# A change to a kernel

A Trainium2 kernel in raw Bass. Each change is traced through the code before it is run; then its result is given, and at the end why.

## The inputs

From the reference program:

~~~python
kernel_name = 'mk_hybrid_d1_jaxref_r8_f778f1'
~~~

The reference program's inputs, by name, type and shape:

~~~text
L0_attn_a_x: float32 [1, 1024, 256]
L0_attn_a_Win: float32 [12320, 256]
L0_attn_a_Wout: float32 [256, 2048]
L0_attn_a_A_log: float32 [32]
L0_attn_a_dt_bias: float32 [32]
L0_attn_a_conv_w_x: float32 [32, 64, 4]
L0_attn_a_conv_w_b: float32 [32, 128, 4]
L0_attn_a_conv_w_c: float32 [32, 128, 4]
L0_attn_b_in_proj_w: float32 [256, 1344]
L0_attn_b_conv_w: float32 [768, 4]
L0_attn_b_conv_b: float32 [768]
L0_attn_b_A_log: float32 [64]
L0_attn_b_D: float32 [64]
L0_attn_b_dt_bias: float32 [64]
L0_attn_b_norm_w: float32 [512]
L0_attn_b_out_proj_w: float32 [512, 256]
L0_ffn_wa: float32 [256, 16]
L0_ffn_rg: float32 [16, 256, 128]
L0_ffn_rgb: float32 [16, 128]
L0_ffn_rw1: float32 [16, 256, 128]
L0_ffn_rb1: float32 [16, 128]
L0_ffn_rw2: float32 [16, 128, 256]
L0_ffn_rb2: float32 [16, 256]
L0_ffn_sg: float32 [2, 256, 128]
L0_ffn_sgb: float32 [2, 128]
L0_ffn_sw1: float32 [2, 256, 128]
L0_ffn_sb1: float32 [2, 128]
L0_ffn_sw2: float32 [2, 128, 256]
L0_ffn_sb2: float32 [2, 256]
~~~

## The kernel

This version passes the check below. Parts that the changes do not touch are left out, as marked.

~~~python
from contextlib import ExitStack
import numpy as np
import concourse.bass as bass
from concourse import mybir
from concourse.alu_op_type import AluOpType as ALU
ACT = mybir.ActivationFunctionType
F32 = mybir.dt.float32
F32R = mybir.dt.float32r
F16 = mybir.dt.float16
BF16 = mybir.dt.bfloat16
I32 = mybir.dt.int32
AX_X = mybir.AxisListType.X
P = 128
T, D = 1024, 256
NC = T // P
KD = D // P
TAPS = 4
NS = 128
BANK = 512
# ... lines 20 to 23 left out
HB, PB = 64, 8
# ... lines 25 to 28 left out
SUB = P // 2
# ... lines 30 to 39 left out
E, F, SH = 16, 128, 2
# ... lines 41 to 43 left out
CHOICES = 2
LISTS = CHOICES * NC
BLOCKS = (CHOICES * T - E) // P + E
LISTED = BLOCKS + 1
PADS = 6
RING = 4
GROUPED = 4
DENSE = CHOICES * T // P
UPS = 8
SETTLED = E - 1
# ... lines 54 to 69 stand in the diff
    return ap[:, c * P:(c + 1) * P]
BUSY_NORM = ((12, 4, 4, 0), (5, 5, 5, 0), (45, 5, 5, 0), (5, 5, 5, 0))
BUSY_NARROW = (4, 2, 6, 2)
# ... lines 73 to 76 left out
    def wait_ge(self, sem, value):
        if value > self.reached.get(sem.name, 0):
            self.engine.wait_ge(sem, value)
            self.reached[sem.name] = value
# ... lines 81 to 156 left out
PLACE_FROM = {("ln", 2, 0): 0, "cumhT": 2}
def places():
    at, had, place, ahead = 0, {}, {}, {}
    for u in FILLED:
        at = PLACE_FROM.get(u, at) % 4
        place[u], ahead[u], had[at] = at, had.get(at), u
        at += 1
    return place, ahead
PLACE, AHEAD = places()
# ... lines 166 to 170 left out
TILE_E = [PAIRS * TILES_A, PAIRS * TILES_A + 2 * SH + 2 + 2 * XT]
# ... lines 172 to 176 left out
LIGHT_B = (1, 2, 3, 4, 5)
# ... lines 178 to 192 left out
    for base in TILE_E:
# ... lines 194 to 199 left out
    for row in ROWS:
# ... lines 201 to 207 left out
                   "hi3", "lo0", "lo1", "lo2", "lo"]}
DECAY_POOL = ["u", "um1", "err", "sum", "corr", "dt", "a", "floor", "quant", "hi", "lo", "dtl", "wd0", "wd", "dec",
              "elo2a", "elo2"]
# ... lines 211 to 217 stand in the diff
def n_decay(side, name):
    return (len(DECAY_DVE["a"]) if side == "b" else 0) + DECAY_DVE[side].index(name) + 1
def n_decay_pool(name):
# ... lines 221 to 223 left out
def n_router(n, name):
    return len(ROUTER) * n + ROUTER.index(name) + 1
PLACES = [(p, half) for half in range(2) for p in range(SH)]
STEPS = PLACES
# ... lines 228 to 234 stand in the diff
 wb0 cb nw dskip ci_st ci0 ci1 ci2 mv0 mv1 mv2
 const zero ln_stat ln_mean ln_eps ln_rstd ln_v ln_hi unit proj dve_done act_done hi split narrow
 tap0 tap term light silu z decay decay_act expo expo_sel expd ud state square sq_sum nrm normed decay_pool nar_zero ln_bias
 tables pads biasT biasT_s owned owned_s ringw0 ringw1 ringw2 ringw3 ringw4 ringw5 ringw6 ringw7 gelu hid down router res x_sh x_y x_out ranked marked listed
 blk_t blk_ht blk_up blk_gelu blk_hid blk_dn blk_y blk_o blk_r blk_w
 bconst cw_half fixed pad piece masked masked_p y_zero gated_hi gated_lo wo_hi wo_lo out_split heads ud_b st_half tile_y y_out squared gates rms x_b x_a x_s out_lo x_lo sq_acc sq""".split()
def hybrid_block(nc, io):
    with ExitStack() as ctx:
        def sb(name, shape, dtype=F32):
            return ctx.enter_context(nc.sbuf_tensor(name, shape, dtype))
        sem = Sems(nc, ctx, SEMS)
# ... lines 246 to 248 left out
        ident = sb("ident", [P, P])
        tri = sb("tri", [P, P])
        ones = sb("ones", [P, P])
        revidx = sb("revidx", [P, E])
        neghalf = sb("neghalf", [P, 2 * NC])
        wa_e = sb("wa_e", [P, KD, E])
        gb = sb("gb", [P, EXPERTS])
# ... lines 256 to 262 stand in the diff
        bn6 = sb("bn6", [P, NC, 6])
        bn2 = sb("bn2", [P, NC, 2])
        rstd = sb("rstd", [P, NC])
        eps_rstd = sb("eps_rstd", [P, NC])
        nbias = sb("nbias", [P, NC])
        bcast = [sb(f"bcast{i}", [P, T])[:, :] for i in range(4)]
        narrow_rows = bcast[3]
# ... lines 270 to 275 left out
        psum = ctx.enter_context(nc.psum_tensor("psum", [P, 8 * BANK], F32))
# ... lines 277 to 282 left out
        arena = sb("arena", [P, ARENA])
        def lay_out(**sizes):
            at, out = 0, {}
# ... lines 286 to 310 left out
        term_a = v[:, NC // 2:NC, :].rearrange("p c d -> p (c d)")
        def term_of(j, i):
# ... lines 313 to 319 stand in the diff
        assert EXPERTS * WORDS + KD * STRETCH + 2 * F + D + 2 * F == 18944
        w_e = G_["w"].rearrange("p (s n) -> p s n", s=EXPERTS)
        aff, key = (G_[n].rearrange("p (e c) -> p e c", c=NC) for n in ("aff", "key"))
        S_e = G_["S"].rearrange("p (e c) -> p e c", c=NC)
        one = G_["one"].rearrange("p (k e c) -> p k e c", k=CHOICES, c=NC)
# ... lines 325 to 332 stand in the diff
        token, result = G_["token"].bitcast(I32), G_["result"].bitcast(I32)
        counted, done_a, done_b = (G_[n].rearrange("p (i e) -> p i e", i=2) for n in ("nb", "pa", "pb"))
        gate_e = G_["yT"][:, STRETCH:STRETCH + 3 * BANK].rearrange("p (r t) -> p r t", r=3)
        hid_e = G_["yT"][:, STRETCH - 2 * BANK:STRETCH].rearrange("p (r t) -> p r t", r=2)
        bias_rows, b2_rows = G_["rows"][0:EXPERTS, 0:2 * F], G_["rows"][0:EXPERTS, 2 * F:2 * F + D]
        gathered = bcast[0].rearrange("p (r d) -> p r d", r=RING)
        given = bcast[1].rearrange("p (r d) -> p r d", r=RING)
        hT_e = G_["hT"].rearrange("p (k t) -> p k t", k=KD)
        yT_e = G_["yT"].rearrange("p (k t) -> p k t", k=KD)
        gate_b, hid_b = (G_[n].rearrange("p (r n) -> p r n", r=2) for n in ("gate_b", "hid_b"))
# ... lines 343 to 396 left out
        def bank_of(unit):
            at = 4 + PLACE[unit]
            return psum[:, at * BANK:(at + 1) * BANK]
# ... lines 400 to 406 stand in the diff
        turn_bank = psum[:, 7 * BANK:8 * BANK]
        ranks = rank_bank[:, 0:NC * E].rearrange("p (c e) -> p e c", e=E)
        counts = rank_bank[:, NC * E:(NC + 1) * E]
        def result_rows(k, q):
            at = k * T + 2 * q * P
            return scratch_y[at:at + 2 * P, :].rearrange("(c p) d -> p c d", c=2)
# ... lines 413 to 422 left out
        def sync_program(sp):
# ... lines 424 to 469 left out
            def load_experts(name, first, last):
                i = first - SH if first >= SH else E
                es = slice(i, i + last - first)
                for k in range(KD):
                    for g, up in enumerate(("wg", "wu")):
                        at = (2 * k + g) * F
                        load(name, w_e[:, first:last, at:at + F], io[up][es, :, k, :].rearrange("e p f -> p e f"))
                load(name, w_e[:, first:last, 2 * KD * F:WORDS], io["wd"][es].rearrange("e f d -> f e d"))
            def first_experts(n):
                if n == 0:
# ... lines 480 to 486 left out
                    on.wait_ge(sem["dve_done"], N_DVE["F", PAIRS - 1, 1])
# ... lines 488 to 494 left out
            def experts(n):
# ... lines 496 to 507 left out
                for r in range(RING):
                    on.wait_ge(sem[f"sct{r}"], 16 * n_given(n, DENSE - 1, r))
                for q in range(NC // 2):
                    load(f"yl{q}", y_e[:, 0, 2 * q:2 * q + 2, :], result_rows(0, q))
            def copy_weights(n):
                done = BLOCKS * n
                on.wait_ge(sem["router"], n_router(n, "at_w"))
# ... lines 515 to 523 left out
                        on.wait_ge(sem["blk_ht"], DENSE * n + j - RING + 1)
# ... lines 525 to 531 left out
                on.wait_ge(sem["down"], len(STEPS))
# ... lines 533 to 584 left out
        def tensor_program(pe):
# ... lines 586 to 605 left out
            def layer_norm(k, q):
                bank = open_bank(("ln", k, q))
                if k == 2:
                    on.wait_ge(sem["x_sh"], NC // 2)
                keep_busy(bank, BUSY_NORM[k][q])
                for c in (2 * q, 2 * q + 1):
                    on.wait_ge(sem["ln_v"], NC * k + c + 1)
                    on.wait_ge(sem["ident"], 16)
                    for i in range(KD):
                        at = (c % 2) * KD + i
# ... lines 616 to 624 left out
            def narrow_half(k, units, n, half):
# ... lines 626 to 630 left out
                for o, (q, (i, j)) in enumerate((q, p) for q in range(KD) for p in PRODUCTS):
                    at = (i * KD + q) * HB
# ... lines 633 to 669 left out
            def first_layer():
# ... lines 671 to 722 left out
                def project_out(units):
                    for unit in units:
# ... lines 725 to 729 left out
                        _, g, q, dh = unit
# ... lines 731 to 737 left out
                def last_split_out():
# ... lines 739 to 742 left out
                    for i in range(GROUP):
                        for c in range(NC):
                            for n, (iw, ih) in enumerate(PRODUCTS):
                                m = pe.matmul(psum[:, c * D:(c + 1) * D],
                                              gated_parts(i)[:, ih, c // 4, c % 4 * P:(c % 4 + 1) * P],
                                              split_down[:, i, iw], start=(i == 0 and c % 2 == 0 and n == 0), stop=False,
                                              skip_group_check=True)
                    m.then_inc(sem["out_split"], 1)
                def last_out(i):
                    j = PAIRS - GROUP + i
                    on.wait_ge(sem["dve_done"], N_DVE["F", j, 1])
# ... lines 754 to 803 left out
            def experts(n):
                k, first = 2 * n + 1, TILE_E[n]
                def up(s, parts=(0, 1)):
                    p, half = STEPS[s]
                    if s >= 2:
                        on.wait_ge(sem["hid"], len(STEPS) * n + s - 1)
                    elif n == 0:
                        on.wait_ge(sem["x_s"], 2 * s + 2)
                    else:
                        on.wait_ge(sem["y_out"], 2 * XT)
                        on.wait_ge(sem["rms"], 1)
                    for part in parts:
                        product(wide_of(s)[:, part * BANK:(part + 1) * BANK], first + 2 * p + part, half, k)
                def out_cols(c):
                    return psum[:, 4 * BANK + c * D:4 * BANK + (c + 1) * D]
                def down(s, chunks=range(NC // 2)):
                    p, half = STEPS[s]
                    on.wait_ge(sem["hid"], len(STEPS) * n + s + 1)
                    on.wait_ge(sem["act_done"], N_ACT["narT", n])
                    on.wait_ge(sem["dve_done"], N_DVE["nar1", n])
                    if half == 1:
                        on.wait_ge(sem["router"], n_router(n, "result"))
# ... lines 826 to 830 left out
                    if i == NC // 2 - 1:
                        m.then_inc(sem["down"], 1)
                def rank():
                    on.wait_ge(sem["tables"], N_TABLES)
                    on.wait_ge(sem["router"], n_router(n, "mask"))
                    for s in range(1, NC + 1):
                        at = (NC - s) * E
                        pe.matmul(rank_bank[:, 0:(NC + 1) * E], ones16[:, :], mask16[:, at:at + (NC + 1) * E],
                                  start=(s == 1), stop=False, skip_group_check=True)
                    pe.matmul(rank_bank[:, 0:NC * E], tri16[:, :], mask, start=False, stop=True,
                              skip_group_check=True).then_inc(sem["ranked"], 1)
# ... lines 842 to 851 stand in the diff
                    on.wait_ge(sem["ub"], 16)
                    for i, columns in enumerate((gb, ub)):
                        m = pe.transpose(turn_bank[0:EXPERTS, i * F:(i + 1) * F], columns[:, :], ident[:, :])
                    m.then_inc(sem["biasT"], 1)
                def own_biases():
                    on.wait_ge(sem["router"], n_router(n, "whose"))
                    on.wait_ge(sem["hid"], len(STEPS) * (n + 1))
                    on.wait_ge(sem["b2"], 16 * (n + 1))
                    for g in range(2):
                        pe.matmul(own_bank[:, g * LISTED:(g + 1) * LISTED], bias_rows[0:E, g * F:(g + 1) * F],
                                  whose[0:E, :], start=True, stop=True, skip_group_check=True)
                    for k2 in range(KD):
                        m = pe.matmul(own_bank[:, (2 + k2) * LISTED:(3 + k2) * LISTED], chunk(b2_rows, k2), whose,
                                      start=True, stop=True, skip_group_check=True)
                    m.then_inc(sem["owned"], 1)
                def turn_in(i):
# ... lines 868 to 876 stand in the diff
                    done = BLOCKS * n
                    slot_w, bank = ring_up[:, j % UPS, :], up_banks[j % 2]
                    on.wait_ge(sem[f"ringw{j % UPS}"], 16 * n_ringed(n, j))
                    on.wait_ge(sem["blk_ht"], DENSE * n + min(j + 1, DENSE))
                    on.wait_ge(sem["pads"], PADS * (n + 1))
                    if j >= 2:
                        on.wait_ge(sem["blk_hid"], done + j - 1)
                    for g in range(2):
                        for i in range(KD):
                            m = pe.matmul(bank[:, g * F:(g + 1) * F], slot_w[:, (2 * i + g) * F:(2 * i + g + 1) * F],
                                          hT_e[:, i, bass.ds(at, P)], start=(i == 0), stop=(i == KD - 1),
                                          skip_group_check=True)
                    m.then_inc(sem["blk_up"], 1)
                def block_down(j):
                    done = BLOCKS * n
                    slot_w = ring_down[:, j % RING, :]
# ... lines 893 to 902 stand in the diff
                    on.wait_ge(sem["blk_y"], BLOCKS * n + i + SETTLED + 1)
                    on.wait_ge(sem["x_sh"], NC // 2 * (n + 1))
                    on.wait_ge(sem["blk_r"], DENSE * n + i)
                    for dh in range(KD):
                        m = pe.transpose(row_bank[:, dh * P:(dh + 1) * P], yT_e[:, dh, i * P:(i + 1) * P], ident[:, :])
                    m.then_inc(sem["blk_o"], 1)
                head(E, k, narrow_units(n), 2 * n + 1, lambda: up(0))
                up(1)
                turn_biases()
                down(0)
# ... lines 913 to 921 stand in the diff
                for j in range(BLOCKS + 2):
                    if j < BLOCKS:
                        if j % GROUPED == 0:
                            at = block_values(at_s, mybir.EngineType.PE, j, 0, DENSE * P,
                                              "a place in the sorted rows, capped at their end")
# ... lines 927 to 941 stand in the diff
                    if n == BESIDE:
                        on.wait_ge(sem["dve_done"], N_DVE["ln", 2, 3])
                        on.wait_ge(sem["act_done"], N_ACT["dt1", "b"])
                    elif not before:
                        on.wait_ge(sem["blk_y"], BLOCKS)
                        on.wait_ge(sem["blk_r"], DENSE)
# ... lines 948 to 977 left out
                def add_states(c):
                    on.wait_ge(sem["ud_b"], c + 1)
                    on.wait_ge(sem["act_done"], N_ACT["Bs", 1])
                    for n in (2 * c, 2 * c + 1):
                        if n < STATES:
                            rs = slice(n % 2 * SUB, (n % 2 + 1) * SUB)
                            bank = open_bank(("add", n))
                            pe.matmul(bank, chunk(B["Bs"], c)[rs], ud_b[rs, c % 2, :], start=True, stop=True).then_inc(
# ... lines 986 to 1104 left out
        def scalar_program(act):
# ... lines 1106 to 1160 left out
            def first_layer():
# ... lines 1162 to 1218 left out
                def gated_hi(j):
                    on.wait_ge(sem["dve_done"], N_DVE["F", j, 1])
# ... lines 1221 to 1305 left out
            def expert_weights(n, p):
                first, slot = TILE_E[n], w_e[:, p]
# ... lines 1308 to 1311 left out
            def experts(n):
                k, first = 2 * n + 1, TILE_E[n]
                def gelu(s):
# ... lines 1315 to 1317 left out
                    if s >= 3:
                        on.wait_ge(sem["hid"], len(STEPS) * n + s - 2)
                    act.activation(gate_e[:, s % 3, :], wide_of(s)[:, 0:BANK], ACT.Gelu,
                                   bias=gb[:, E + p:E + p + 1]).then_inc(sem["gelu"], 1)
                def block_gelu(j):
                    done = BLOCKS * n
                    on.wait_ge(sem["blk_up"], done + j + 1)
                    if j >= 2:
                        on.wait_ge(sem["blk_hid"], done + j - 1)
                    act.activation(gate_b[:, j % 2, :], up_banks[j % 2][:, 0:F], ACT.Gelu,
                                   bias=owned[:, 0, j:j + 1]).then_inc(sem["blk_gelu"], 1)
# ... lines 1329 to 1335 stand in the diff
                    on.wait_ge(sem["biasT"], n + 1)
                    act.copy(bias_rows, turn_bank[0:EXPERTS, 0:2 * F]).then_inc(sem["biasT_s"], 1)
# ... lines 1338 to 1341 left out
                act.activation(aff, bank_of(unit)[:, 0:NC * E].rearrange("p (c e) -> p e c", c=NC), ACT.Exp,
# ... lines 1343 to 1348 left out
                act.copy(G_["own"], own_bank).then_inc(sem["owned_s"], 1)
                on.wait_ge(sem["owned_s"], n + 1)
                on.wait_ge(sem["router"], n_router(n, "at_s"))
                for j in range(BLOCKS + 1):
                    if j < BLOCKS:
                        block_gelu(j)
                    if j >= 1:
                        if (j - 1) % GROUPED == 0:
                            at = block_values(at_s, mybir.EngineType.Activation, j - 1, 0, DENSE * P,
                                              "a place in the sorted rows, capped at their end")
                        block_out(j - 1, at[(j - 1) % GROUPED])
                for r in range(RING):
                    on.wait_ge(sem[f"sct{r}"], 16 * n_given(n, DENSE - 1, r))
                for q in range(NC // 2):
                    act.dma_start(y_e[:, 1, 2 * q:2 * q + 2, :], result_rows(1, q)).then_inc(sem[f"yl{q}"], 16)
            def second_layer():
# ... lines 1365 to 1367 left out
                def first_tap(i):
# ... lines 1369 to 1375 left out
                    if i in LIGHT_B:
                        far, place = TAPS - 1, LIGHT_B.index(i)
                        if place >= TERMS_B:
                            on.wait_ge(sem["light"], n_light_b(LIGHT_B[place - TERMS_B]))
# ... lines 1380 to 1486 left out
        def vector_program(dve):
# ... lines 1488 to 1519 left out
            def add_out(units):
                for unit in units:
# ... lines 1522 to 1527 left out
                    _, g, q, dh = unit
# ... lines 1529 to 1603 left out
            def first_layer():
# ... lines 1605 to 1629 left out
                def mask(j, g, q):
# ... lines 1631 to 1739 left out
            def experts(n):
                k, first = 2 * n + 1, TILE_E[n]
                def hidden(s):
                    p, half = STEPS[s]
                    on.wait_ge(sem["proj"], n_proj(first + 2 * p + 1, half))
                    on.wait_ge(sem["gelu"], len(STEPS) * n + s + 1)
                    on.wait_ge(sem["ub"], 16)
                    if s >= 2:
                        on.wait_ge(sem["down"], len(STEPS) * n + s - 1)
# ... lines 1749 to 1755 left out
                def after(name):
                    on.wait_ge(sem["router"], n_router(n, name))
                def first_best(i, tag):
                    dve.tensor_reduce(best[:, i], by_chunk(aff), AX_X, ALU.min).then_inc(sem["router"], 1)
                    after("max" + tag)
                    dve.tensor_tensor(key, aff, over_e(best[:, i]), ALU.is_equal).then_inc(sem["router"], 1)
# ... lines 1762 to 1764 left out
                                      ALU.mult).then_inc(sem["router"], 1)
                    after("key" + tag)
                    dve.tensor_reduce(G_["km"], by_chunk(key), AX_X, ALU.max).then_inc(sem["router"], 1)
                    after("km" + tag)
                    dve.tensor_tensor(one[:, i], key, over_e(G_["km"]), ALU.is_equal).then_inc(sem["router"], 1)
                    after("one" + tag)
                def route_first():
                    on.wait_ge(sem["act_done"], N_ACT["narT", n])
                    dve.tensor_scalar(aff, aff, 1.0, FARTHEST, ALU.add, ALU.min).then_inc(sem["router"], 1)
# ... lines 1774 to 1776 left out
                                             op1=ALU.add).then_inc(sem["router"], 1)
# ... lines 1778 to 1782 left out
                                      ALU.add).then_inc(sem["router"], 1)
                def shares():
                    dve.reciprocal(G_["best"], G_["best"]).then_inc(sem["router"], 1)
                    after("each")
                    dve.tensor_tensor(G_["den"], best[:, 0], best[:, 1], ALU.add).then_inc(sem["router"], 1)
                    after("sum")
                    dve.reciprocal(G_["den"], G_["den"]).then_inc(sem["router"], 1)
                    after("share")
                    dve.tensor_tensor(share, best, G_["den"].unsqueeze(1).to_broadcast([P, CHOICES, NC]),
                                      ALU.mult).then_inc(sem["router"], 1)
                def places():
                    def at(ap, back=0):
                        return ap[:, :, 8 - back:8 - back + E]
                    on.wait_ge(sem["ranked"], n + 1)
                    dve.tensor_copy(counted[:, 1, 8:8 + E], counts).then_inc(sem["router"], 1)
                    dve.tensor_scalar(counted[:, 0, 8:8 + E], counts, P / 2 - 0.5, ROUND_P, ALU.add, ALU.add).then_inc(
                        sem["router"], 1)
                    after("up")
                    dve.tensor_scalar(counted[:, 0, 8:8 + E], counted[:, 0, 8:8 + E], ROUND_P, None,
                                      ALU.subtract).then_inc(sem["router"], 1)
                    after("count")
                    for src, dst, back in ((counted, done_a, 1), (done_a, done_b, 2), (done_b, done_a, 4),
                                           (done_a, done_b, 8)):
                        dve.tensor_tensor(at(dst), at(src), at(src, back), ALU.add).then_inc(sem["router"], 1)
                        after(f"by{back}" if back < 8 else "ends")
                    dve.scalar_tensor_tensor(out=G_["st"], in0=done_b[:, 1, 8:8 + E], scalar=-1.0,
                                             in1=counted[:, 1, 8:8 + E], op0=ALU.add,
                                             op1=ALU.subtract).then_inc(sem["router"], 1)
                    after("starts")
                    dve.tensor_tensor(S_e, ranks, spread(G_["st"], NC),
                                      ALU.add).then_inc(sem["router"], 1)
                    after("place")
                    dve.tensor_tensor(picked, one, S_e.unsqueeze(1).to_broadcast([P, CHOICES, E, NC]),
                                      ALU.mult).then_inc(sem["router"], 1)
                    after("picked")
# ... lines 1818 to 1838 stand in the diff
                        sem["router"], 1)
                    after("second")
                    dve.tensor_tensor(token, list_bank, G_["flag"], ALU.add).then_inc(sem["router"], 1)
                    dve.tensor_copy(result, list_bank).then_inc(sem["router"], 1)
# ... lines 1843 to 1846 left out
                def owners():
                    dve.tensor_tensor(before_b, spread(floors[0:E, :], E),
                                      done_b[0:E, 0, 8:8 + E].unsqueeze(1).to_broadcast([E, LISTED, E]),
                                      ALU.is_ge).then_inc(sem["router"], 1)
                    after("before")
                    dve.tensor_reduce(nth, before_b, AX_X, ALU.add).then_inc(sem["router"], 1)
                    after("nth")
                    dve.tensor_scalar(nth, nth, E - 1.0, None, ALU.min).then_inc(sem["router"], 1)
                    after("capped")
                    dve.tensor_scalar(at_w, nth[0:1, :], float(WORDS), float(ROUTED_FROM), ALU.mult, ALU.add).then_inc(
                        sem["router"], 1)
                    dve.tensor_scalar(whose[0:E, :], nth, lane[0:E, 0:1], None, ALU.is_equal).then_inc(sem["router"], 1)
                def skips():
                    dve.tensor_tensor(G_["spare"], counted[:, 0, 8:8 + E], counted[:, 1, 8:8 + E],
                                      ALU.subtract).then_inc(sem["router"], 1)
                    after("spare")
                    dve.tensor_tensor(before_b, before_b, G_["spare"][0:E, :].unsqueeze(1).to_broadcast([E, LISTED, E]),
                                      ALU.mult).then_inc(sem["router"], 1)
                    after("skipped")
                    dve.tensor_reduce(skipped, before_b, AX_X, ALU.add).then_inc(sem["router"], 1)
                    after("less")
                    dve.tensor_tensor(at_f, floors[0:E, :], skipped, ALU.subtract).then_inc(sem["router"], 1)
                    after("from")
# ... lines 1870 to 1876 stand in the diff
                    on.wait_ge(sem["blk_gelu"], done + j + 1)
                    on.wait_ge(sem["owned_s"], n + 1)
                    if j >= 2:
                        on.wait_ge(sem["blk_dn"], done + j - 1)
                    dve.scalar_tensor_tensor(out=hid_b[:, j % 2, :], in0=up_banks[j % 2][:, F:2 * F],
                                             scalar=owned[:, 1, j:j + 1], in1=gate_b[:, j % 2, :], op0=ALU.add,
                                             op1=ALU.mult).then_inc(sem["blk_hid"], 1)
                def weights_in(j, at):
                    if j >= RING:
                        on.wait_ge(sem["blk_dn"], BLOCKS * n + j - RING + 1)
                    dve.tensor_copy(ring_down[:, j % RING, :], down_e[:, bass.ds(at, D)]).then_inc(sem["blk_w"], 1)
                def rows_out(i):
                    on.wait_ge(sem["blk_o"], DENSE * n + i + 1)
                    if i >= RING:
                        on.wait_ge(sem[f"sct{i % RING}"], 16 * n_given(n, i - RING, i % RING))
# ... lines 1892 to 1902 stand in the diff
                narrowed()
                route_first()
# ... lines 1905 to 1907 left out
                hidden(2)
                tokens()
# ... lines 1910 to 1931 stand in the diff
                        shares()
                    if j in ADD_V_AT:
                        add_v(ADD_V_AT.index(j))
                    if j in ADD_SHARED_AT:
                        add_shared(ADD_SHARED_AT.index(j))
# ... lines 1937 to 1939 left out
                    for q in range(NC // 2):
                        add_experts(1, q)
            def add_experts(n, q):
# ... lines 1943 to 1948 stand in the diff
                            on.wait_ge(sem["x_y"], NC * n + c + 1)
                        dve.scalar_tensor_tensor(out=x[:, c, :], in0=y_e[:, i, c, :], scalar=share[:, i, c:c + 1],
                                                 in1=x[:, c, :], op0=ALU.mult, op1=ALU.add).then_inc(
# ... lines 1952 to 1956 left out
            def second_layer():
# ... lines 1958 to 1972 left out
                def second_piece(hl, name):
                    on.wait_ge(sem["piece"], hl + 1)
                    dve.tensor_tensor(pieces[:, :, hl, 1, :], bank_of(name).rearrange("p (q t) -> p q t", t=P),
                                      pieces[:, :, hl, 0, :].bitcast(F32), ALU.subtract).then_inc(sem["dve_done"], 1)
# ... lines 1977 to 2005 left out
                def mask(k):
                    for j in by_dve(k):
                        buf = expo_buf(k, j)
                        on.wait_ge(sem["act_done"], N_ACT["D", 4 * k + j])
# ... lines 2010 to 2109 left out
        def gpsimd_program(pool):
# ... lines 2111 to 2128 left out
            def select(r3, fill):
                return pool.affine_select(out=r3, in_=r3, compare_op=ALU.is_ge, fill=fill, base=0,
                                          pattern=[[0, NC], [1, P]], channel_multiplier=-1)
            def first_layer():
# ... lines 2133 to 2193 left out
                def softplus_out():
# ... lines 2195 to 2198 left out
                    pool.tensor_scalar(s["dec"], s["t2"], 1.0, None, ALU.subtract).then_inc(sem["decay_pool"], 1)
                    after("um1")
                    pool.tensor_tensor(s["t1"], s["dec"], s["t1"], ALU.subtract).then_inc(sem["decay_pool"], 1)
# ... lines 2202 to 2209 left out
                    pool.tensor_tensor(s["dt"], s["t0"], s["t1"], ALU.subtract).then_inc(sem["decay_pool"], 1)
                def log_decay():
# ... lines 2212 to 2223 left out
                    pool.tensor_scalar(s["hi"], s["t1"], QUANTUM, None, ALU.subtract).then_inc(sem["decay_pool"], 1)
                    after("hi")
                    pool.tensor_tensor(s["lo"], s["t0"], s["hi"], ALU.subtract).then_inc(sem["decay_pool"], 1)
                def factors():
# ... lines 2228 to 2231 left out
                    pool.tensor_tensor(s["wd"], s["tothi"], s["cumhi"], ALU.subtract).then_inc(sem["decay_pool"], 1)
# ... lines 2233 to 2291 left out
            def expert_weights(n, p):
                slot = w_e[:, p]
# ... lines 2294 to 2296 left out
            def experts(n):
                def clear_pads():
# ... lines 2299 to 2301 left out
                        pool.memset(ap[:, :, 0:8], 0.0).then_inc(sem["pads"], 1)
                    pool.memset(hT_e[:, :, DENSE * P:], 0.0).then_inc(sem["pads"], 1)
                    on.wait_ge(sem["unit"], N_FILLED["narT", n])
# ... lines 2305 to 2311 stand in the diff
                    pool.indirect_dma_start(gathered[:, i % RING, :], None, scratch_v,
                                            bass.IndirectOffsetOnAxis(token[:, i:i + 1], 0)).then_inc(
                                                sem[f"gth{i % RING}"], 16)
                def scatter(i):
                    on.wait_ge(sem["blk_r"], DENSE * n + i + 1)
                    pool.indirect_dma_start(scratch_y, bass.IndirectOffsetOnAxis(result[:, i:i + 1], 0),
                                            given[:, i % RING, :], None).then_inc(sem[f"sct{i % RING}"], 16)
# ... lines 2319 to 2326 left out
                on.wait_ge(sem["router"], n_router(n, "token"))
                for i in range(DENSE):
                    gather(i)
                on.wait_ge(sem["router"], n_router(n, "result"))
                for i in range(DENSE):
                    scatter(i)
            def fixed(part):
                done = [(0, 11, 5)[part]]
                def after():
                    done[0] += 1
                    on.wait_ge(sem["bconst"], done[0])
                def select(out, compare, fill, base, pattern, step):
                    pool.affine_select(out=out, in_=out, compare_op=compare, fill=fill, base=base, pattern=pattern,
                                       channel_multiplier=step).then_inc(sem["bconst"], 1)
# ... lines 2341 to 2366 left out
            def second_layer():
# ... lines 2368 to 2386 left out
                def mask(k):
                    for j in range(4):
                        if j not in by_dve(k):
                            buf = expo_buf(k, j)
                            on.wait_ge(sem["act_done"], N_ACT["D", 4 * k + j])
# ... lines 2392 to 2426 left out
            pool.memset(neghalf[:, :], -0.5).then_inc(sem["const"], 1)
            pool.memset(narrow_flat[:, :].bitcast(F32), 0.0).then_inc(sem["nar_zero"], 1)
# ... lines 2429 to 2435 stand in the diff
                          allow_small_or_imprecise_dtypes=True).then_inc(sem["tables"], 1)
            first_layer()
# ... lines 2438 to 2447 left out
def kernel(**inputs):
# ... lines 2449 to 2468 left out
    def up(routed, shared):
        return np.concatenate([routed, shared]).reshape(EXPERTS, KD, P, F).transpose(0, 2, 1, 3)
# ... lines 2471 to 2505 left out
~~~

## The check

Each version is built for the chip and then run in the instruction-level simulator with its race detector on. The run must end, and the outputs must be finite and agree with the reference within bounds. A version can fail by a data race, a semaphore race, a deadlock, NaN or inf, wrong values, a read of memory that it has not written, or a refusal by the build. The simulator fills memory that was never written with NaN and refuses most reads of bytes that still belong to an earlier tile. The race detector takes semaphore waits and drains, with what follows from them, as order. Queue order serves between TensorE's matmuls and transposes, except in the row-tile case below; on another engine it does not order a compute instruction's write after an earlier compute instruction's read, whatever the distance. It also counts as data races, when nothing orders them, two engines on one PSUM bank and 32-partition quadrant, reads included; two matmuls from different row tiles of one tiling mode into one bank and quadrant; and two Pool instructions in which different Q7 cores both read or both write the same 16 partitions, the cores being counted from each operand's start partition. A wait on an engine's compute instruction covers its earlier compute instructions. Most reads of SBUF or PSUM bytes last written under another tensor's name are refused, padding included.

## Change 1, to the kernel above

~~~diff
--- before.py
+++ after.py
@@ -54,16 +54,16 @@
 CONSTANTS_AT = (6, 8, 10, 13, 18)
 WORDS = 2 * KD * F + D
 ROUTED_FROM = SH * WORDS
-ROUND_P = 1.5 * 2.0 ** 30
+ROUND_P, ROUND_SUB = 1.5 * 2.0 ** 30, 1.5 * 2.0 ** 29
 FARTHEST = 1.6e38
 N_LOADS = (20, 30)
-N_TABLES = 6
+N_TABLES = 7
 DECAY_FLOOR = -105.0
 QUANTUM = 1.5 * 2.0 ** 13
 MASKED = -30000.0
 PRODUCTS = ((0, 0), (1, 0), (0, 1))
 def turned_after(j):
-    return [1] if j == 0 else [2, 3] if j == 1 else [j + 2] if j + 2 < DENSE else []
+    return [j + 2] if j + 2 < DENSE else []
 def spread(ap, n):
     return ap.unsqueeze(len(ap.shape)).to_broadcast([*ap.shape, n])
 def chunk(ap, c):
@@ -211,7 +211,7 @@
 DECAY_ACT = {"a": ["alog", "eexp", "ln", "elo", "eneg", "ehi", "wd", "dec"], "b": ["alog", "eexp", "ln", "inv"]}
 ROUTER = ["inc", "max1", "eq1", "key1", "km1", "one1", "aff2", "max2", "eq2", "key2", "km2", "one2", "mask"]
 ROUTER += ["members", "up", "count", "by1", "by2", "by4", "ends", "starts"]
-ROUTER += ["place", "picked", "slot", "high", "base", "mark", "row", "hot0", "hot1", "second", "token", "result"]
+ROUTER += ["place", "picked", "slot", "high", "base", "mark", "row", "hot", "second", "token", "result"]
 ROUTER += ["before", "nth", "capped", "at_w", "whose", "spare", "skipped", "less", "from", "at_s"]
 ROUTER += ["each", "sum", "share", "parts"]
 FIELDS = ("dt", "t1", "hi", "cumlo", "tothi", "totlo", "t0", "t2", "t3", "lo", "cumhi", "wd", "dec")
@@ -228,7 +228,7 @@
 STEP_OF = {place: s for s, place in enumerate(PLACES)}
 SHARES_AT = 3
 ADD_V_AT = (1, 2, 3, 4)
-ADD_SHARED_AT = (5, 6, 7, 8)
+ADD_SHARED_AT = (None, None, 7, 8)
 NARROW_AT = 12
 SEMS = """x0 x1 x2 x3 x4 x5 x6 x7 ident tri rev cw wdt dtb alog wa0 wa1 wo0 scratch
  row0 row1 row2 row3 wsh wrt wae gb ub b2 v_st yl0 yl1 yl2 yl3 gth0 gth1 gth2 gth3 sct0 sct1 sct2 sct3
@@ -256,7 +256,8 @@
         ub = sb("ub", [P, EXPERTS])
         tri16 = sb("tri16", [P, P], BF16)
         ones16 = sb("ones16", [P, P], BF16)
-        column = sb("column", [P, P], F16)
+        column = sb("column", [P, SUB], F16)
+        halves = sb("halves", [P, P // SUB * DENSE])
         person = sb("person", [P, LISTS])
         floors = sb("floors", [P, LISTED])
         lane = sb("lane", [P, 1])
@@ -313,7 +314,7 @@
             return y2 if (j, i) == (0, LIGHT[1]) else term_a
         STRETCH = DENSE * P + P
         G_ = lay_out(w=EXPERTS * WORDS, hT=KD * STRETCH, rows=2 * F + D, gate_b=2 * F, wout=XT * D, yT=KD * STRETCH,
-                     hid_b=2 * F, mark=LISTS * DENSE // 2, aff=NC * E, key=NC * E, one=CHOICES * NC * E, mask=NC * E,
+                     hid_b=2 * F, mark=LISTS * DENSE, aff=NC * E, key=NC * E, one=CHOICES * NC * E, mask=NC * E,
                      S=NC * E, own=4 * LISTED, best=LISTS, km=NC, den=NC, share=LISTS, slot=LISTS,
                      high=LISTS, base=LISTS, row=LISTS, nb=2 * (8 + E), pa=2 * (8 + E), pb=2 * (8 + E), st=E,
                      spare=E, token=DENSE, result=DENSE, flag=DENSE)
@@ -325,8 +326,8 @@
         picked = bcast[3][:, T - CHOICES * NC * E:T].rearrange("p (k e c) -> p k e c", k=CHOICES, c=NC)
         mask16 = G_["mask"].bitcast(BF16)
         mask = mask16[:, NC * E:2 * NC * E]
-        mark = G_["mark"].bitcast(F16).rearrange("p (i b) -> p i b", b=DENSE)
-        hot = bcast[2].bitcast(F16).rearrange("p (i r) -> p i r", r=P)
+        mark = G_["mark"].bitcast(F16).rearrange("p (i b) -> p i b", b=P // SUB * DENSE)
+        hot = bcast[2].bitcast(F16)[:, 0:LISTS * SUB].rearrange("p (i r) -> p i r", r=SUB)
         best = G_["best"].rearrange("p (k c) -> p k c", k=CHOICES)
         share = G_["share"].rearrange("p (k c) -> p k c", k=CHOICES)
         slot = G_["slot"].rearrange("p (k c) -> p k c", k=CHOICES)
@@ -400,7 +401,8 @@
         def wide_of(turn):
             return wide[turn % 2]
         up_banks = [psum[:, i * BANK:i * BANK + 2 * F] for i in (0, 3)]
-        out_bank, in_bank, row_bank = (psum[:, i * BANK:i * BANK + D] for i in (1, 2, 2))
+        out_banks, in_banks = ([psum[:, i * BANK:i * BANK + D] for i in pair] for pair in ((1, 5), (2, 4)))
+        row_bank = psum[:, 2 * BANK:2 * BANK + D]
         own_bank = psum[:, BANK:BANK + 4 * LISTED]
         rank_bank = psum[:, 6 * BANK:7 * BANK]
         list_bank = rank_bank[:, 2 * P:2 * P + DENSE]
@@ -842,10 +844,12 @@
                 def members():
                     on.wait_ge(sem["router"], n_router(n, "place"))
                     on.wait_ge(sem["marked"], n + 1)
-                    for i in range(LISTS):
-                        on.wait_ge(sem["router"], n_router(n, f"hot{i // NC}"))
-                        m = pe.matmul(list_bank, hot[:, i, :], mark[:, i, :], start=(i == 0), stop=(i == LISTS - 1),
-                                      skip_group_check=True)
+                    on.wait_ge(sem["router"], n_router(n, "hot"))
+                    for h in range(P // SUB):
+                        for i in range(LISTS):
+                            m = pe.matmul(list_bank[h * SUB:(h + 1) * SUB, :], hot[:, i, :],
+                                          mark[:, i, h * DENSE:(h + 1) * DENSE], start=(i == 0), stop=(i == LISTS - 1),
+                                          skip_group_check=True)
                     m.then_inc(sem["listed"], 1)
                 def turn_biases():
                     on.wait_ge(sem["gb"], 16)
@@ -868,9 +872,12 @@
                     done = DENSE * n
                     on.wait_ge(sem["hid"], len(STEPS) * (n + 1))
                     on.wait_ge(sem[f"gth{i % RING}"], 16 * n_given(n, i, i % RING))
-                    on.wait_ge(sem["blk_ht"], done + i)
+                    if i == 1:
+                        on.wait_ge(sem["x_sh"], NC // 2 * n + 1)
+                    if i >= 2:
+                        on.wait_ge(sem["blk_ht"], done + i - 1)
                     for k2 in range(KD):
-                        m = pe.transpose(in_bank[:, k2 * P:(k2 + 1) * P], gathered[:, i % RING, k2 * P:(k2 + 1) * P],
+                        m = pe.transpose(in_banks[i % 2][:, k2 * P:(k2 + 1) * P], gathered[:, i % RING, k2 * P:(k2 + 1) * P],
                                          ident[:, :])
                     m.then_inc(sem["blk_t"], 1)
                 def block_up(j, at):
@@ -893,10 +900,12 @@
                     on.wait_ge(sem["blk_w"], done + j + 1)
                     on.wait_ge(sem["blk_hid"], done + j + 1)
                     on.wait_ge(sem["owned_s"], n + 1)
-                    if j >= 1:
-                        on.wait_ge(sem["blk_y"], done + j)
+                    if j == 1:
+                        on.wait_ge(sem["x_sh"], NC // 2 * n + 2)
+                    if j >= 2:
+                        on.wait_ge(sem["blk_y"], done + j - 1)
                     for dh in range(KD):
-                        m = pe.matmul(out_bank[:, dh * P:(dh + 1) * P], slot_w[:, dh * P:(dh + 1) * P], hid_b[:, j % 2, :],
+                        m = pe.matmul(out_banks[j % 2][:, dh * P:(dh + 1) * P], slot_w[:, dh * P:(dh + 1) * P], hid_b[:, j % 2, :],
                                       start=True, stop=True, skip_group_check=True)
                     m.then_inc(sem["blk_dn"], 1)
                 def turn_out(i):
@@ -913,9 +922,8 @@
                 rank()
                 down(1)
                 up(2)
-                up(3, (0,))
                 members()
-                up(3, (1,))
+                up(3)
                 down(2)
                 own_biases()
                 on.wait_ge(sem["router"], n_router(n, "at_s"))
@@ -927,15 +935,16 @@
                         if j == 0:
                             turn_in(0)
                             down(3, (0, 1))
+                            turn_in(1)
                         block_up(j, at[j % GROUPED])
                     for i in turned_after(j):
                         turn_in(i)
                     if j < 2:
                         down(3, (2 + j,))
+                    if 1 <= j <= BLOCKS:
+                        block_down(j - 1)
                     if j >= SETTLED + 2:
                         turn_out(j - SETTLED - 2)
-                    if 1 <= j <= BLOCKS:
-                        block_down(j - 1)
             def second_layer():
                 def project(n, halves=(0, 1)):
                     before = [SEQ_B[m] for m in range(n) if WIDE_B[m] == WIDE_B[n]]
@@ -1329,7 +1338,7 @@
                 def block_out(j, at):
                     on.wait_ge(sem["blk_dn"], BLOCKS * n + j + 1)
                     for k2 in range(KD):
-                        m = act.activation(yT_e[:, k2, bass.ds(at, P)], chunk(out_bank, k2), ACT.Identity,
+                        m = act.activation(yT_e[:, k2, bass.ds(at, P)], chunk(out_banks[j % 2], k2), ACT.Identity,
                                            bias=owned[:, 2 + k2, j:j + 1])
                     m.then_inc(sem["blk_y"], 1)
                 def biases_out():
@@ -1818,21 +1827,19 @@
                     dve.tensor_reduce(slot, picked.rearrange("p k e c -> p k c e"), AX_X, ALU.add).then_inc(
                         sem["router"], 1)
                     after("slot")
-                    dve.tensor_scalar(G_["high"], G_["slot"], 0.5 - P / 2, ROUND_P, ALU.add, ALU.add).then_inc(
+                    dve.tensor_scalar(G_["high"], G_["slot"], 0.5 - SUB / 2, ROUND_SUB, ALU.add, ALU.add).then_inc(
                         sem["router"], 1)
                     after("high")
-                    dve.tensor_scalar(G_["base"], G_["high"], ROUND_P, None, ALU.subtract).then_inc(sem["router"], 1)
+                    dve.tensor_scalar(G_["base"], G_["high"], ROUND_SUB, None, ALU.subtract).then_inc(sem["router"], 1)
                     after("base")
                     on.wait_ge(sem["tables"], N_TABLES)
-                    dve.tensor_tensor(mark, spread(G_["base"], DENSE),
-                                      floors[:, 0:DENSE].unsqueeze(1).to_broadcast([P, LISTS, DENSE]),
+                    dve.tensor_tensor(mark, spread(G_["base"], P // SUB * DENSE),
+                                      halves[:, :].unsqueeze(1).to_broadcast([P, LISTS, P // SUB * DENSE]),
                                       ALU.is_equal).then_inc(sem["router"], 1)
                     dve.tensor_tensor(G_["row"], G_["slot"], G_["base"], ALU.subtract).then_inc(sem["router"], 1)
                     after("row")
-                    for i in range(LISTS):
-                        m = dve.tensor_scalar(hot[:, i, :], column[:, :], G_["row"][:, i:i + 1], None, ALU.is_equal)
-                        if i % NC == NC - 1:
-                            m.then_inc(sem["router"], 1)
+                    dve.tensor_tensor(hot, spread(G_["row"], SUB), column[:, :].unsqueeze(1).to_broadcast([P, LISTS, SUB]),
+                                      ALU.is_equal).then_inc(sem["router"], 1)
                 def tokens():
                     on.wait_ge(sem["listed"], n + 1)
                     dve.tensor_scalar(G_["flag"], list_bank, float(T), -1.0 * T, ALU.is_ge, ALU.mult).then_inc(
@@ -1870,7 +1877,7 @@
                     dve.tensor_scalar(at_s, at_f[0:1, :], float(DENSE * P), None, ALU.min).then_inc(sem["router"], 1)
                 def block_in(i):
                     on.wait_ge(sem["blk_t"], DENSE * n + i + 1)
-                    dve.tensor_copy(hT_e[:, :, i * P:(i + 1) * P], in_bank.rearrange("p (k t) -> p k t", k=KD)).then_inc(
+                    dve.tensor_copy(hT_e[:, :, i * P:(i + 1) * P], in_banks[i % 2].rearrange("p (k t) -> p k t", k=KD)).then_inc(
                         sem["blk_ht"], 1)
                 def block_hidden(j):
                     done = BLOCKS * n
@@ -1892,11 +1899,14 @@
                     dve.tensor_copy(given[:, i % RING, :], row_bank).then_inc(sem["blk_r"], 1)
                 def add_v(q):
                     cs = slice(2 * q, 2 * q + 2)
+                    if q < 2:
+                        on.wait_ge(sem["x_sh"], NC // 2 * n + q + 1)
                     dve.tensor_tensor(x[:, cs, :], x[:, cs, :], v[:, cs, :], ALU.add).then_inc(sem["res"], 1)
                 def add_shared(q):
                     cs = slice(2 * q, 2 * q + 2)
-                    on.wait_ge(sem["down"], len(STEPS) * (n + 1))
-                    on.wait_ge(sem["res"], NC // 2 * n + q + 1)
+                    on.wait_ge(sem["down"], len(STEPS) * n + (2 if q < 2 else len(STEPS)))
+                    if q >= 2:
+                        on.wait_ge(sem["res"], NC // 2 * n + q + 1)
                     dve.tensor_tensor(x[:, cs, :], psum[:, 4 * BANK + 2 * q * D:4 * BANK + (2 * q + 2) * D].rearrange(
                         "p (c d) -> p c d", c=2), x[:, cs, :], ALU.add).then_inc(sem["x_sh"], 1)
                 hidden(0)
@@ -1910,22 +1920,23 @@
                 owners()
                 hidden(3)
                 skips()
+                add_shared(0)
                 on.wait_ge(sem["ln_v"], NC * (2 * n + 2))
                 on.wait_ge(sem["wrt"], 16 * N_LOADS[n])
                 after("at_w")
-                block_in(0)
                 for j in range(BLOCKS + 2):
-                    if j == 0:
-                        block_in(1)
                     if j < BLOCKS:
                         if j % GROUPED == 0:
                             at = block_values(at_w, mybir.EngineType.DVE, j, ROUTED_FROM, ROUTED_FROM + (E - 1) * WORDS,
                                               "a count of experts, capped at the last one")
                         weights_in(j, at[j % GROUPED])
-                        block_hidden(j)
-                    if j >= 1:
+                        if j == 0:
+                            block_in(0)
+                            add_shared(1)
+                            block_in(1)
                         for i in turned_after(j):
                             block_in(i)
+                        block_hidden(j)
                     if j >= SETTLED + 2:
                         rows_out(j - SETTLED - 2)
                     if j == SHARES_AT:
@@ -1943,6 +1954,7 @@
                 on.wait_ge(sem[f"yl{q}"], 16 * CHOICES * (n + 1))
                 on.wait_ge(sem["router"], n_router(n, "parts"))
                 on.wait_ge(sem["x_sh"], NC // 2 * n + q + 1)
+                on.wait_ge(sem["res"], NC // 2 * n + q + 1)
                 for i in range(CHOICES):
                     for c in (2 * q, 2 * q + 1):
                         if i:
@@ -2305,7 +2317,7 @@
                     pool.memset(whose, 1.0).then_inc(sem["pads"], 1)
                 def marks():
                     on.wait_ge(sem["router"], n_router(n, "mark"))
-                    pool.tensor_tensor(mark, mark, spread(person[:, :], DENSE), ALU.mult).then_inc(sem["marked"], 1)
+                    pool.tensor_tensor(mark, mark, spread(person[:, :], P // SUB * DENSE), ALU.mult).then_inc(sem["marked"], 1)
                 def gather(i):
                     if i >= RING:
                         on.wait_ge(sem["blk_t"], DENSE * n + i - RING + 1)
@@ -2429,7 +2441,8 @@
             for g in range(2):
                 pool.memset(st_a[:, g, 0, :], 0.0).then_inc(sem["zero"], 1)
             pool.memset(ones16[:, :], 1.0).then_inc(sem["tables"], 1)
-            for table, pattern, base, step in ((column, [[1, P]], 0, 0), (person, [[P, LISTS]], 0, 1),
+            for table, pattern, base, step in ((column, [[1, SUB]], 0, 0), (person, [[P, LISTS]], 0, 1),
+                                               (halves, [[SUB, P // SUB], [P, DENSE]], 0, 0),
                                                (lane, [[1, 1]], 0, 1),
                                                (floors, [[P, LISTED]], 0, 0)):
                 pool.iota(table[:, :], pattern=pattern, base=base, channel_multiplier=step,
~~~

### Trace

1. Hunks in order.
- Constants: `ROUND_SUB`, `N_TABLES` 6 to 7, `turned_after` now `[j + 2]`.
- `ROUTER`: `hot0`, `hot1` become `hot`. `ADD_SHARED_AT` is `(None, None, 7, 8)`.
- SBUF: `column` is 64 wide; new `halves` [P, 32]; `mark` doubles to 256 words; `hot` is [P, 16, 64] in `bcast[2]`.
- PSUM: `out_banks` are banks 1 and 5, `in_banks` 2 and 4, `row_bank` 2.
- PE: `members` in two halves; new waits in `turn_in` and `block_down`; `up(3)` whole after `members`; `turn_in(1)` early; `block_down` before `turn_out`.
- ACT: `block_out` reads the alternating bank.
- DVE: rounding, `mark` and `hot` rebuilt; `block_in` alternates; `add_shared(0)` and `(1)` come before `add_v`; the loop is reordered; `add_experts` also waits on `res`.
- Pool: `marks` is wider; a `halves` iota is added.

2. Rounding. 1.5·2^29 lies in [2^29, 2^30), so the fp32 spacing is 2^6 = 64. `slot + 0.5 - 32` for slot 0 is -31.5, giving 0; slot 63 is 31.5, giving 0; slot 64 is 32.5, giving 64; slot 2047 is 2015.5, giving 1984. Base is 64·floor(slot/64) and row is 0..63. No tie can occur because every value ends in .5 and 32 is never hit.

3. Tables. The iota pattern `[[SUB, 2], [P, DENSE]]` gives 64h + 128b at index 16h + b, 32 values up to 1984. `mark` slice `h * DENSE:(h + 1) * DENSE` selects base 64h + 128b, and output row 64h + r, column b, is position 128b + 64h + r, the old layout. The output AP is flat [P, 32] against a two-level pattern of 32 elements; the counts agree, and the Trainium skill does not say whether the shapes must match. That remains a small build risk. Increments: `ones16` plus five iotas is 6. The old count was 5 against a constant of 6, so one increment comes from unprinted code; the new total is 7, equal to `N_TABLES`.

4. Sizes. `mark` is 256 words = 512 fp16 = 16 × 32. `hot` uses 1024 of the 2048 fp16 of `bcast[2]`. `column` loses 128 bytes and `halves` takes 128. The arena layout grows by 512 bytes per partition; `ARENA` and its limit are left out. The assert on 18944 sums 13824 + 4352 + 256 + 256 + 256 and does not include `mark`. Fields after `mark` shift by 128 words, and their overlap with other layouts is not printed.

5. Operand legality of `hot`: `row` is fp32, `column` fp16, output fp16. Are mixed inputs allowed? Pool's `marks` already mixes fp16 `mark` and fp32 `person`, and the Vector page has each stream converted to fp32. Row values reach 63, exact in fp16. Token numbers reach 128·15 + 127 = 2047, exact in fp16.

6. `members`. K is 128 in both halves, so there is one row tile; the outputs start at partitions 0 and 64, M = 64. The Trainium skill's PSUM page says a starting matmul clears bits over its bank in the quadrants written: h=0 clears quadrants 0 and 1, h=1 clears 2 and 3. Neither group damages the other. All 128 rows of `list_bank` are written before `listed`. Ranks in bank 6 were read before `place`, which PE waits for. Router counts: mark, row and hot each increment once, in list order, then `second` comes from `flag`. Uses of the old names in unprinted lines cannot be checked.

7. Shared output banks. `STEPS` is (0,0), (1,0), (0,1), (1,1). Half 0 fills chunks 0..3 in banks 4 and 5; half 1 fills banks 6 and 7. Is bank 4 complete when `down` reaches 4n+2? Steps 0 and 1 are both half 0, so yes. `add_shared(0)` reads bank 4 and raises `x_sh` to 4n+1; `add_shared(1)` reads bank 5 and raises it to 4n+2. `turn_in(1)` waits 4n+1 before writing bank 4, and `block_down(1)` waits 4n+2 before writing bank 5. Both collisions close. `down(2)` and `down(3)` stay in 6 and 7.

8. `x` hazards. `add_shared(0)` now comes before DVE's own `ln_v` wait. Could it overwrite `x` under the layer norm? PE's `layer_norm` waits `ln_v` for each chunk before its transposes, and `rank()` before `down(1)` needs the router mask, made from the head over all tokens. `down` at 4n+2 carries that order. `add_v(0)` and `(1)` wait `x_sh` q+1; `add_shared(2)` and `(3)` wait `res` q+1; `add_experts` waits both. Each write of `x` is ordered. `v` is read only after the `ln_v` wait.

9. Bank reuse. `turn_in(i)`, i≥2, waits `blk_ht` i-1, so `block_in(i-2)` has read that bank. `turn_in(0)` on bank 2 waits `hid` 4(n+1), after the reads of `up(3)`. `block_down(j)`, j≥2, waits `blk_y` j-1, so `block_out(j-2)` is done. `block_down(0)` on bank 1 waits `owned_s`. For `turn_out(0)` on bank 2, the last even `block_in` is 14, and `block_up(15)` already waited `blk_ht` 16.

10. Deadlock, first trips. PE j=0: `turn_in(0)`, `down(3,(0,1))`, `turn_in(1)` (needs `x_sh` 4n+1, which DVE gives after `skips` from `down` 4n+2), `block_up(0)` (`blk_ht` 1), `turn_in(2)` (`blk_ht` 1). DVE j=0: `weights_in(0)`, `block_in(0)`, `add_shared(1)`, `block_in(1)`, `block_in(2)`, `block_hidden(0)`. `block_in(2)` needs `blk_t` 3, which PE reaches once `block_up(0)` has `blk_ht` 1. No cycle. j=1: `block_up(1)` needs `blk_ht` 2; `turn_in(3)` needs 2; `block_down(0)` needs `blk_hid` 1, given on DVE's j=0.

11. Middle and last trips. j=7: `block_up(7)` needs `blk_hid` 6 and `blk_ht` 8, `turn_in(9)` needs `blk_ht` 8, and DVE gave all of these by j=5 or j=6. `add_shared(2)` at 7 needs all of `down(3)`, finished on PE at j=1, and `res` 4n+3 from j=3. j=13 turns block 15, the last. j=17: `block_down(16)` needs `blk_hid` 17 from DVE j=16; `turn_out(0)` needs `blk_y` 16, and ACT's `block_out(15)` does not depend on it. j=32: `turn_out(15)` needs `blk_y` 31, after `block_down(30)` at j=31.

12. Before that loop: `up(3)` after `members` needs `hid` 4n+2; `hot` depends on `ranked`, issued before `up(2)`. `down(2)` needs `result`, which DVE makes after `listed`. No reverse wait appears in the printed lines.

13. Overlays. `block_out(0)` writes `yT`, over `gate_e` and possibly `hid_e`. Could `down(3)` still read `hid_e`? PE issues `down(3,(3,))` before `block_down(0)`. The Trainium skill's TensorE page states that matmuls complete in program order, so `blk_dn` covers it; moving `block_down` ahead of `turn_out` alone keeps this.

14. After the loop, `layer_norm(2, 0)` opens bank 4, and `keep_busy` writes there having waited on `x_sh`. Is `block_in(15)` finished? PE's `turn_out(15)` waited `blk_r` 15 and `blk_y` 31. `rows_out(14)` follows `block_in(15)` on DVE, and `blk_y` 31 covers ACT's last read of bank 5 (block 29). Closed.

15. Weighing. No fault was found in the printed lines. What is left is the flat iota shape, unprinted arena overlap, and the SP wait on `blk_ht`, whose purpose is left out and which now rises earlier relative to `block_hidden`. The riskiest new access is `turn_in(1)` into bank 4 after the shared output, closed by `on.wait_ge(sem["x_sh"], NC // 2 * n + 1)`. The forecast is a pass.

Verdict before the run: it passes the check (chance of passing: 81 in 100).

### Result

The version failed with a data race.

~~~text
RaceCondition: Single-core race (core 0)
WRITE(arena) without proper synchronization with prior op WRITE(arena) which is Activation instruction #567, but this WRITE is only synchronized with Activation instructions through #566.
Prior Instruction I-10046 : ACT Activation out=[dt.float32@arena_set:R[Activation_tmp_10044][[31456, 128], [1, 128]]] in=[dt.float32@psum_set+512:[[4096, 128], [1, 128]], dt.float32@arena_set+25664:[[31456, 128], [1, 1]], 1, 0] func=ActivationFunctionType.Identity 
Current Instruction I-10064 : ACT Activation out=[dt.float32@arena_set:R[Activation_tmp_10062][[31456, 128], [1, 128]]] in=[dt.float32@psum_set+2560:[[4096, 128], [1, 128]], dt.float32@arena_set+25665:[[31456, 128], [1, 1]], 1, 0] func=ActivationFunctionType.Identity 
~~~

## Trying a fix

The message names two ACT activations. I-10046 reads `psum_set+512`, bank 1, with bias column 25664; I-10064 reads `psum_set+2560`, bank 5, with column 25665. They are the first chunks of `block_out(0)` and `block_out(1)`. Both write `yT_e` at register offsets `bass.ds(at, P)`. These offsets are 128·j minus the skipped padding, so neighbouring blocks may overlap, and the later block must overwrite the earlier one's padding. Formerly `block_down(j)` waited for `blk_y` at `done + j`, which put `block_out(j)` after `block_out(j - 1)`. The change's `on.wait_ge(sem["blk_y"], done + j - 1)` protects the alternating bank but does not put `block_out(j)` after `block_out(j - 1)`, and ACT queue order does not count. A repair must order successive writes of `yT_e`. A wait in `block_out` does that and keeps both output banks; restoring the PE wait would undo the overlap. `block_in` writes fixed disjoint columns and needs no such wait.

~~~diff
--- before.py
+++ after.py
@@ -1338,4 +1338,5 @@
                 def block_out(j, at):
                     on.wait_ge(sem["blk_dn"], BLOCKS * n + j + 1)
+                    on.wait_ge(sem["blk_y"], BLOCKS * n + j)
                     for k2 in range(KD):
                         m = act.activation(yT_e[:, k2, bass.ds(at, P)], chunk(out_banks[j % 2], k2), ACT.Identity,
~~~

The wait for `BLOCKS * n + j` covers both chunks of `block_out(j - 1)`, and its increment is already ahead in the ACT queue, so no cycle arises and no count changes. The main hidden risk is `turn_out(i)`, which now follows `block_down(i + 16)`. At most 15 · 127 columns are skipped before a real block, so block i + 16 starts beyond the tile read. Unprinted arena overlaps and waits remain; a pass is likely. Chance of passing: 84 in 100.

The patched version passed the check.

The run confirms that ordering successive `block_out` calls on ACT ends the race, though the patched version was not run on a chip. The patch cures the fault and keeps both output banks; it gives up only the overlap of one `block_out` with the previous one's completion. For the reported pair the quoted `done + j - 1` wait is not reached: under `if j == 1:` PE waits for `x_sh`. Restoring PE's wait for `blk_y` at `done + j` would also order the pair, but it would take back the wait that the change relaxed.

## Why change 1 failed

The deciding rule is the check's: waits and drains count as order, and ACT's queue does not order two of its writes to the same bytes. Before the change PE carried the order, from `blk_y` through `block_down(j)` and `blk_dn` to `block_out(j)`. The Trainium skill's PSUM page calls ScalarE's queue strict FIFO, so harm on a chip is unclear.

The trace in hindsight. Step 9 stopped short, though what it says of the banks holds. It took `on.wait_ge(sem["blk_y"], done + j - 1)` as protection for the output bank alone and closed once `block_out(j-2)` had read it. The old wait's second duty, ordering ACT's writes to `yT_e`, was not listed. Step 13 did look at `yT`, but only against PE's reads of `hid_e`, not against the previous `block_out`.

The printed code shows the gap. In the failing version the only wait in `block_out` is on `blk_dn`, and `skips()` subtracts the padding, so that starts can lie closer than 128 rows apart. Following `blk_dn` 2 backwards reaches `blk_hid` 2 and `block_gelu(1)`, which ACT issues before `block_out(0)`; nothing on that path follows `block_out(0)`. The patched version supplies that missing wait.

The recounted wait values in steps 9 to 11 and 14 agree with the code; what failed is step 15's conclusion that no fault stood in the printed lines.

To carry over. When double-buffering a PSUM bank relaxes a wait, list every access which that wait ordered through other engines, including successive writes by the consumer to register-addressed, overlapping destinations, and check each again.
